# A change to a kernel

A Trainium2 kernel in raw Bass. Each change is traced through the code before it is run; then its result is given, and at the end why.

## The inputs

From the reference program:

~~~python
kernel_name = 'mk_hybrid_d1_jaxref_r8_0edd76'
~~~

The reference program's inputs, by name, type and shape:

~~~text
L0_attn_a_hidden_states: float32 [4, 512, 512]
L0_attn_a_Wqkv: float32 [512, 544]
L0_attn_a_Wo: float32 [512, 512]
L0_attn_b_wq: float32 [512, 4096]
L0_attn_b_wk: float32 [512, 1024]
L0_attn_b_wv: float32 [512, 1024]
L0_attn_b_wo: float32 [4096, 512]
L0_ffn_c1_w: float32 [16, 512]
L0_ffn_c2_w: float32 [1792, 16]
L0_ffn_w1: float32 [1792, 512]
L0_ffn_w2t: float32 [1792, 512]
~~~

## The kernel

This version passes the check below. Parts that the changes do not touch are left out, as marked.

~~~python
from contextlib import ExitStack
import concourse.bass as bass
import numpy as np
from concourse import mybir
F32 = mybir.dt.float32
F32R = mybir.dt.float32r
BF16 = mybir.dt.bfloat16
ALU = mybir.AluOpType
ACT = mybir.ActivationFunctionType
AX = mybir.AxisListType
P = 128
NB, S, D = 4, 512, 512
DT = D // P
ST = S // P
TOK = NB * S
LN_EPS = 1e-5
INTER, SPARSE, RANK = 1792, 32, 16
IT = INTER // P
CH = 256
NCH = INTER // CH
CBLK = 2 * CH // SPARSE
CROWS = 96
def f32(ap):
    return ap.bitcast(F32)
# ... lines 25 to 31 left out
    def __init__(self, e, sem, before=0):
        self.e, self.sem, self.before, self.n = e, sem, before, 0
# ... lines 34 to 37 left out
def ffn(nc, tag, drams, xt, consts, out=None, rank=None):
    c1, c2, w1, w2t = drams
    ident, identb, ones, rev = consts
    with ExitStack() as st:
        sb, ps, sem = sb_in(nc, st), ps_in(nc, st), sem_in(nc)
# ... lines 43 to 50 left out
        zh, zl = (sb(f"{tag}z_{x}", [P, DT, S], F32R) for x in ("high", "low"))
        zf = sb(f"{tag}z", [P, DT, S])
# ... lines 53 to 56 left out
        first = sb(f"{tag}first_max", [P, CBLK], BF16)
# ... lines 58 to 69 left out
        c_in, c_high, c_low = (sem(f"{tag}c_{x}") for x in ("landed", "high_ready", "low_ready"))
        w_in = [sem(f"{tag}w_landed{i}") for i in range(NCH)]
# ... lines 72 to 85 left out
        zh_ready, zl_ready = sem(f"{tag}z_high_ready"), sem(f"{tag}z_low_ready")
# ... lines 87 to 265 left out
            def normalise(it, chain):
                e.wait_ge(y0_ready, of_ln(it, 1) + 1)
                chain(e.scalar_tensor_tensor(tmp[2][:, :], tmp[0][:, :], -0.5, tmp[1][:, :], ALU.mult, ALU.mult))
                chain(e.tensor_tensor(tmp[2][:, :], tmp[2][:, :], tmp[1][:, :], ALU.mult))
                chain(e.scalar_tensor_tensor(tmp[0][:, :], tmp[2][:, :], 1.5, tmp[1][:, :], ALU.add, ALU.mult))
                e.tensor_tensor(zf[:, :, :], zf[:, :, :], tmp[0][:, :].unsqueeze(1).broadcast_to([P, DT, S]),
                                ALU.mult).then_inc(z_ready, 1)
            def low_z(it):
                for d in range(DT):
                    e.wait_ge(zh_ready, of_ln(it, DT) + d + 1)
                    e.tensor_tensor(zl[:, d], zf[:, d], f32(zh[:, d]), ALU.subtract).then_inc(zl_ready, 1)
# ... lines 277 to 348 left out
            def square(it, d):
                if d == 0:
                    aux_done(e, it, "mean")
                if d >= 2:
                    e.wait_ge(sq_added, it * 3 + 1)
                e.activation(tmp[d % 2][:, :], zf[:, d], ACT.Square).then_inc(sq_ready, 1)
# ... lines 355 to 360 left out
            def high_z(it):
                e.wait_ge(z_ready, of_ln(it, 1) + 1)
                if it is not None:
                    e.wait_ge(h_full, it * IT + IT)
                for d in range(DT):
                    e.copy(zh[:, d], zf[:, d]).then_inc(zh_ready, 1)
# ... lines 367 to 414 left out
        def _(e):
            def sum_x(it, chain):
                e.wait_ge(z_ready, it + 1)
                if not first_batch(it):
                    e.wait_ge(acc_added, it - 1)
                here = xt[:, :, bass.ts(batch_after(it), S)]
                chain(e.tensor_tensor(tmp[2][:, :], here[:, 0], here[:, 1], ALU.add))
                chain(e.tensor_tensor(tmp[2][:, :], tmp[2][:, :], here[:, 2], ALU.add))
                e.tensor_tensor(tmp[2][:, :], tmp[2][:, :], here[:, 3], ALU.add).then_inc(x_summed, 1)
            def sum_squares(it, n):
                e.wait_ge(sq_ready, it * DT + n + 2)
                if n:
                    e.wait_ge(sq_added, it * 3 + n)
                e.tensor_tensor(tmp[2][:, :], tmp[0][:, :] if n == 0 else tmp[2][:, :], tmp[(n + 1) % 2][:, :],
                                ALU.add).then_inc(sq_added, 1)
# ... lines 430 to 446 left out
            def low_w1(i):
                e.wait_ge(w1_high, i + 1)
                e.tensor_tensor(w1l[:, 2 * i:2 * i + 2], w1_raw[:, 2 * i:2 * i + 2], f32(w1h[:, 2 * i:2 * i + 2]), ALU.subtract).then_inc(w1_low, 1)
            def low_w2(i):
                e.wait_ge(w2_high, i + 1)
                e.tensor_tensor(w2l[:, 2 * i:2 * i + 2], w2_raw[:, 2 * i:2 * i + 2], f32(w2h[:, 2 * i:2 * i + 2]), ALU.subtract).then_inc(w2_low, 1)
# ... lines 453 to 455 left out
AH, AD = 32, 16
HEADS = AH // 2
KV = 48
R_QHI, R_QLO, R_BIAS, R_MAX, R_QHI2, R_ZERO = 0, 16, 32, 38, 40, 56
HALVES = [slice(0, 64), slice(64, P)]
QUADS = ST * (ST + 1)
# ... lines 462 to 467 stand in the diff
def col_tile(half, j):
    return 32 * ((j + 2 * half) % 4)
def causal_attention(nc, drams, x, tables, xt, consts):
    ident, identb, ones = consts[:3]
    eye_in, ones_in, masks_in, q_rows, k_rows = tables
    wqkv, wo = drams
    with ExitStack() as st:
        sb, ps, sem = sb_in(nc, st), ps_in(nc, st), sem_in(nc, "a_")
        q_dram = nc.dram_tensor("a_q_stacked", [2, 64, HEADS, S], F32).ap()
        k_dram = nc.dram_tensor("a_k_stacked", [P, S], F32).ap()
        o_dram = nc.dram_tensor("a_out_raw", [NB, AH * AD, S], F32).ap()
        sums_dram, inv_dram = (nc.dram_tensor(f"a_exp_{x}", [NB, AH, S], F32).ap() for x in ("sums", "inverses"))
# ... lines 480 to 482 left out
        woh, wol = (sb(f"a_wo_{x}", [P, DT, D], F32R) for x in ("high", "low"))
# ... lines 484 to 491 left out
        zh, zl = (sb(f"a_z_{x}", [P, DT, S], F32R) for x in ("high", "low"))
        zf = sb("a_z", [P, DT, S])
        tmp = [sb(f"a_ln_tmp{i}", [P, S]) for i in range(3)]
        pf = sb("a_probs", [P, 8, S])
        ot = sb("a_out", [P, 2, 2, 4, P])
# ... lines 497 to 499 left out
        with ExitStack() as early:
            wo_raw = sb_in(nc, early)("a_wo_raw", [P, DT, D])
        at, inv = sb("a_out_tile", [P, DT, S]), sb("a_out_inverse", [P, DT, S])
        sums = sb("a_sums_tile", [P, AH * S // P])
        ath, atl = (sb(f"a_out_{x}", [P, DT, S], F32R) for x in ("high", "low"))
        mx = sb("a_max", [P, 2, AH])
        mh, ml = (kxh[0:AH, n * 2 * P:(n + 1) * 2 * P].rearrange("p (a q) -> p a q", a=2) for n in range(2))
        work = [ps(f"a_work{i}", [P, S]) for i in range(WORK)]
        sbank = [ps(f"a_scores{i}", [P, S]) for i in range(SCORE)]
        obank = [ps(f"a_o_sum{i}", [P, S]) for i in range(2)]
        work_full, work_free = [[sem(f"work_{x}{i}") for i in range(WORK)] for x in ("full", "free")]
        scores_full, exp_done, pv_done, o_copied = sem("scores_full"), sem("exp_done"), sem("pv_done"), sem("o_copied")
        m_high, m_low, m_landed = sem("m_high"), sem("m_low"), [sem(f"m_landed{i}") for i in range(2)]
        kv_high, kv_low, vt_copied, k_landed = sem("kv_high"), sem("kv_low"), sem("vt_copied"), sem("k_landed")
# ... lines 514 to 519 stand in the diff
        o_stored, sums_landed = [sem(f"o_stored{i}") for i in range(2)], sem("sums_landed")
        inv_ready, inv_stored, out_landed = sem("inv_ready"), sem("inv_stored"), [sem(f"out_landed{m}") for m in range(DT)]
# ... lines 522 to 569 stand in the diff
                    if b or s:
                        yield "pv", *divmod(b * QUADS + s - 1, QUADS)
# ... lines 572 to 581 stand in the diff
                for half in range(2):
                    use["max", *step, half] = len(use)
            if kind == "small":
                use[tuple(step)] = len(use)
        def place(*key):
            n = use[key]
            return n % WORK, n // WORK + 1
        def wait(e, sem, value):
            if value > 0:
# ... lines 591 to 596 stand in the diff
            def three(out, w, z, first, last):
                for n, (a, c) in enumerate([(w[0], z[0]), (w[0], z[1]), (w[1], z[0])]):
                    mm = e.matmul(out, a, c, start=first and n == 0, stop=last and n == 2)
                return mm
            def small(kind, b, i):
                k, n = place(kind, b, i)
                bank, full = work[k], work_full[k]
                wait(e, work_free[k], n - 1)
# ... lines 605 to 612 stand in the diff
                                      start=d == 0, stop=d == DT - 1)
                elif kind in ("mean", "var"):
                    if kind == "mean":
# ... lines 616 to 618 left out
                    mm = e.matmul(bank[:, :], ones[:, :], tmp[2][:, :], start=True, stop=True)
                elif kind in ("KV", "Q"):
# ... lines 621 to 623 left out
                    e.wait_ge(zl_ready, (b + 1) * DT)
                    w = (wkvh, wkvl) if kind == "KV" else [x[:, :, i * P:(i + 1) * P] for x in (wh, wl)]
                    out = bank[0:KV, :] if kind == "KV" else bank[:, :]
                    for d in range(DT):
# ... lines 628 to 633 stand in the diff
                elif kind == "mT":
                    done = [place("max", b, i, MAX_PAIRS[i] - 1 - r // 2, 1 - r % 2) for r in range(WORK)]
                    for bank_k, count in done:
                        e.wait_ge(work_free[bank_k], count)
                    mm = e.transpose(bank[0:AH, 0:P], mx[:, i % 2, :], ident[:, :])
# ... lines 639 to 647 stand in the diff
                    e.wait_ge(q_landed[t], 16 * (b + 1))
                    e.wait_ge(k_landed, 96 * (b + 1))
                    if b == 0 and t == 0:
                        e.wait_ge(masks_ready, 3)
                n, nh, q = (t + 1) * P, heads_in(t), slice(t * P, (t + 1) * P)
                places = [place("max", b, t, i, half) for half in range(2)]
# ... lines 654 to 659 left out
                for c in range(2):
                    for half, rows in enumerate(HALVES):
# ... lines 662 to 664 left out
                        if c == 1:
                            mm.then_inc(work_full[places[half][0]], 1)
            def scores(b, p):
                qt, kt, j = pair_of(p)
# ... lines 669 to 679 left out
                for c in range(2) if diagonal else ():
                    for half, rows in enumerate(HALVES):
                        bank = banks[half][:, :].rearrange("p (h q) -> p h q", h=4)
                        cols = slice(0, 64) if c == 0 else slice(0, P)
# ... lines 684 to 687 left out
            def weigh(b, s):
                qt, kt, j = pair_of(2 * s)
                if kt == 0:
                    wait(e, o_copied, 2 * (b * ST + qt))
# ... lines 692 to 697 left out
            for kind, *step in plan():
                if kind == "small":
                    small(*step)
                elif kind == "max":
                    max_scores(*step)
                elif kind == "scores":
# ... lines 704 to 710 stand in the diff
            e.wait_ge(exp_done, NB * UNITS_A)
            for m in range(DT):
# ... lines 713 to 722 stand in the diff
        def _(e):
            def small(kind, b, i):
                k, n = place(kind, b, i)
                bank, full, free = work[k], work_full[k], work_free[k]
                if kind == "mean":
                    e.wait_ge(full, n)
                    wait(e, zl_ready, b * DT)
                    for d in range(DT):
                        e.tensor_tensor(zf[:, d], xt[:, d, b * S:(b + 1) * S], bank[:, :], ALU.subtract).then_inc(centred, 1)
                    e.wait_ge(centred, (b + 1) * DT)
                    e.sem_inc(free, 1)
                elif kind == "var":
                    e.wait_ge(full, n)
                    e.tensor_scalar(tmp[0][:, :], bank[:, :], LN_EPS, None, ALU.add).then_inc(free, 1)
                elif kind == "KV":
                    e.wait_ge(kv_high, b + 1)
                    e.scalar_tensor_tensor(kxl[32:KV, :], bank[32:KV, :], AD ** -0.5, f32(kxh[32:KV, :]), ALU.mult,
                                           ALU.subtract).then_inc(kv_low, 1)
                    e.wait_ge(kv_low, b + 1)
                    e.sem_inc(free, 1)
                elif kind == "Q":
                    e.wait_ge(q_high, b * DT + i + 1)
                    e.tensor_tensor(qsl[:, i % 2], bank[:, :], f32(qsh[:, i % 2]), ALU.subtract).then_inc(q_low, 1)
                    e.wait_ge(q_low, b * DT + i + 1)
                    e.sem_inc(free, 1)
                elif kind == "mT":
                    e.wait_ge(m_high, b * ST + i + 1)
                    e.scalar_tensor_tensor(ml[:, i % 2], bank[0:AH, 0:P], -1.0, f32(mh[:, i % 2]), ALU.mult,
# ... lines 751 to 760 stand in the diff
                    k, n = place("max", b, t, i, half)
                    if i == 0 and half == 0:
                        wait(e, m_high, b * ST + t - 1)
                    e.wait_ge(work_full[k], n)
                    bank = work[k][:, 0:nh * (t + 1) * P].rearrange("p (h k) -> p h k", h=nh)
                    to = HEADS * half + nh * i
                    e.tensor_reduce(mx[:, t % 2, to:to + nh], bank, AX.X, ALU.max).then_inc(work_free[k], 1)
            def inverse_std(b, chain):
                e.wait_ge(seeded, b + 1)
                chain(e.scalar_tensor_tensor(tmp[2][:, :], tmp[0][:, :], -0.5, tmp[1][:, :], ALU.mult, ALU.mult))
                chain(e.tensor_tensor(tmp[2][:, :], tmp[2][:, :], tmp[1][:, :], ALU.mult))
                chain(e.scalar_tensor_tensor(tmp[0][:, :], tmp[2][:, :], 1.5, tmp[1][:, :], ALU.add, ALU.mult))
            def normalise(b, d):
                e.tensor_tensor(zf[:, d], zf[:, d], tmp[0][:, :], ALU.mult).then_inc(z_ready, 1)
            def low_weights(i, lo, raw, hi):
                e.wait_ge(w_high, i + 1)
                e.tensor_tensor(lo, raw, f32(hi), ALU.subtract).then_inc(w_low, 1)
            def invert_sums(b):
# ... lines 779 to 785 stand in the diff
                    small(*step)
                    if step == ["mean", 0, 0]:
# ... lines 788 to 818 stand in the diff
            def small(kind, b, i):
                k, n = place(kind, b, i)
                bank, full, free = work[k], work_full[k], work_free[k]
                if kind == "var":
                    e.wait_ge(free, n)
# ... lines 824 to 826 left out
                elif kind == "KV":
                    e.wait_ge(full, n)
                    wait(e, k_landed, 96 * b)
                    e.copy(vt[:, :], bank[0:AD, :]).then_inc(vt_copied, 1)
                    e.activation(kxh[32:KV, :], bank[32:KV, :], ACT.Copy, scale=AD ** -0.5).then_inc(kv_high, 1)
# ... lines 832 to 845 left out
            def square(b, d):
                e.wait_ge(centred, b * DT + d + 1)
                if b and d >= 2:
                    e.wait_ge(sq_added, 3 * (b - 1) + 1)
                to = tmp[d % 2][:, :] if b else pf[:, d]
                e.activation(to, zf[:, d], ACT.Square).then_inc(sq_ready, 1)
            def high_z(b, d):
                e.wait_ge(z_ready, b * DT + d + 1)
                e.copy(zh[:, d], zf[:, d]).then_inc(zh_ready, 1)
            def exps(b, p):
                g = b * QUADS + p // 2
                for half in range(2):
# ... lines 858 to 861 left out
                    e.activation(pf[:, u % 8], sbank[u % SCORE][:, :], ACT.Exp).then_inc(exp_done, 1)
            def copy_out(b, s):
                qt, kt, j = pair_of(2 * s + 1)
                if kt == qt and j == 3:
                    e.wait_ge(pv_done, b * QUADS + s + 1)
# ... lines 867 to 878 stand in the diff
                    if step == ["mean", 0, 0]:
                        for d in range(DT):
                            square(0, d)
                        e.wait_ge(w_in, 16)
# ... lines 883 to 916 stand in the diff
                chain = Chain(e, pool_step, 2 * (b - 1))
                e.wait_ge(z_ready, b * DT)
                e.wait_ge(x_in[b], 16)
                here = xt[:, :, b * S:(b + 1) * S]
                chain(e.tensor_tensor(tmp[2][:, :], here[:, 0], here[:, 1], ALU.add))
                chain(e.tensor_tensor(tmp[2][:, :], tmp[2][:, :], here[:, 2], ALU.add))
                e.tensor_tensor(tmp[2][:, :], tmp[2][:, :], here[:, 3], ALU.add).then_inc(x_summed, 1)
            def sum_squares(b, n):
                e.wait_ge(sq_ready, b * DT + n + 2)
                if n:
                    e.wait_ge(sq_added, 3 * (b - 1) + n)
                e.tensor_tensor(tmp[2][:, :], tmp[0][:, :] if n == 0 else tmp[2][:, :], tmp[(n + 1) % 2][:, :],
                                ALU.add).then_inc(sq_added, 1)
# ... lines 930 to 941 stand in the diff
                e.memset(v[:, :, AD:], 1.0).then_inc(cleared, 1)
            e.wait_ge(masks_landed, 16)
            e.tensor_copy(eyes[:, :, :], masks_raw[:, 0:2]).then_inc(masks_ready, 1)
            for n, to in ((2, below), (4, above)):
# ... lines 946 to 971 stand in the diff
                e.wait_ge(kv_low, b + 1)
                wait(e, scores_full, (b - 1) * UNITS_A)
                for rows in HALVES:
                    for row, part in ((R_QHI, kxh), (R_QLO, kxh), (R_QHI2, kxl)):
                        r = rows.start + row
                        e.dma_start(f32(keys[b % 2][r:r + AD, :]), f32(part[32:KV, :])).then_inc(k_landed, 16)
            def send_queries(b, m):
# ... lines 979 to 983 left out
                for row, part in ((R_QHI, qsh), (R_QLO, qsl), (R_QHI2, qsh)):
                    to = q_dram[half, row:row + AD, head:head + 8, :].rearrange("d h t -> h d t")
                    e.dma_start(to, f32(part[:, m % 2])).then_inc(q_stored[m % 2], 16)
# ... lines 987 to 994 left out
            def send_max(b, t):
                par = t % 2
                e.wait_ge(m_low, b * ST + t + 1)
                for half in range(2):
                    for row, part in ((R_MAX, mh), (R_MAX + 1, ml)):
# ... lines 1000 to 1020 stand in the diff
                wait(e, inv_stored, 16 * b)
                e.dma_start(sums[:, :], sums_dram[b].rearrange("h (c q) -> (h c) q", c=ST)).then_inc(sums_landed, 16)
            def store_inverses(b):
                e.wait_ge(inv_ready, b + 1)
                e.dma_start(inv_dram[b].rearrange("h (c q) -> (h c) q", c=ST), sums[:, :]).then_inc(inv_stored, 16)
            def load_out(b, m):
                if m == 0:
                    e.wait_ge(wo_low, 1)
                    e.wait_ge(inv_stored, 16 * (b + 1))
                wait(e, at_low, (b - 1) * DT + m + 1)
                e.dma_start(at[:, m], o_dram[b, m * P:(m + 1) * P, :]).then_inc(out_landed[m], 16)
# ... lines 1032 to 1052 stand in the diff
            for m in range(DT):
                send_queries(0, m)
            queries_stored(0)
# ... lines 1056 to 1097 stand in the diff
SM_SCALE = HD ** -0.5
HALF = HD // 2
UNITS = 2 * GRP
BELOW_ALL = -3.0e38
def window_attention(nc, drams, xt, consts, tables):
    ident, ones = consts[0], consts[2]
    wq, wk, wv, wo = drams
    with ExitStack() as st:
        sb, ps, sem = sb_in(nc, st), ps_in(nc, st), sem_in(nc)
# ... lines 1107 to 1109 left out
        woh, wol = (sb(f"wo_{x}", [P, GRP, D], F32R) for x in ("high", "low"))
        wq_raw, wkv_raw = sb("wq_raw", [P, DT, 2 * HD]), sb("wkv_raw", [P, 2, DT, HD])
        wo_raw = sb("wo_raw", [P, GRP, D])
# ... lines 1113 to 1122 left out
        with ExitStack() as early:
            sbe = sb_in(nc, early)
            zf, sq = sbe("y_centred", [P, 2, DT, S]), sbe("y_squares", [P, DT, S])
# ... lines 1126 to 1137 left out
            sem(f"b_ln_{n}") for n in ("mean", "centred", "squared", "summed", "var_read", "seed", "z", "yh", "yl"))
        act_step, dve_step = sem("b_act_step"), sem("b_dve_step")
        tables_in = sem("b_tables_landed")
        raw_in = {n: sem(f"b_{n}_raw_landed") for n in ("wo", "wkv", "wq")}
        w_high, w_low = ({n: sem(f"b_{n}_{x}_ready") for n in ("wo", "wkv", "wq")} for x in ("high", "low"))
# ... lines 1143 to 1161 left out
        def groups(e, before, body, after=None):
# ... lines 1163 to 1215 left out
            def three(out, w, z, first, last, **kw):
                for n, (a, b) in enumerate([(w[0], z[0]), (w[0], z[1]), (w[1], z[0])]):
                    mm = e.matmul(out, a, b, start=first and n == 0, stop=last and n == 2, **kw)
                return mm
# ... lines 1220 to 1342 left out
            def normalise(it, n, chain):
                e.wait_ge(exp_done, (it * UNITS + n + 1) * ST)
                chain(e.reciprocal(share[:, n % 2], total[:, n % 2]))
                for t in range(ST):
                    part = probs[:, n % 2, t, (P if t == 0 else 0):]
                    last = e.tensor_scalar(part, part, share[:, n % 2, t:t + 1], None, ALU.mult)
                last.then_inc(p_ready, 1)
# ... lines 1350 to 1367 left out
            def low_out(it, u):
                e.wait_ge(o_high, it * UNITS + u + 1)
                slot = u // GRP, u % GRP
                e.tensor_tensor(ol[:, slot[0], slot[1]], obank[:, :], f32(oh[:, slot[0], slot[1]]), ALU.subtract)\
                    .then_inc(o_low, 1)
# ... lines 1373 to 1419 left out
            def square(pair, half):
                for d in range(DT):
                    n = (pair * 2 + half) * DT + d
                    e.wait_ge(ln_centred, n + 1)
                    if half:
                        e.wait_ge(ln_summed, n + 1 - DT)
                    e.activation(sq[:, d], zf[:, half, d], ACT.Square).then_inc(ln_squared, 1)
# ... lines 1427 to 1564 left out
    for row, part in ((1, -high * pos), (4, -low * pos)):
# ... lines 1566 to 1581 left out
    after = np.where(k > q, -1.0e30, 0.0).astype(np.float32)
    masks = np.stack([np.tile(m[r], (2, 1)) for m in (eye, after, after.T) for r in HALVES], axis=1)
    q_rows, k_rows = alibi_rows()
# ... lines 1585 to 1593 left out
    for row in range(0, CROWS, 32):
# ... lines 1595 to 1604 left out
        ident, ones = sb("ident", [P, P]), sb("ones", [P, P])
        consts = ident, sb("identb", [P, P], BF16), ones, sb("rankb", [P, SPARSE], BF16)
        xt = st.enter_context(nc.sbuf_tensor("xt", [P, DT, TOK], F32))
# ... lines 1608 to 1633 left out
~~~

## The check

Each version is built for the chip and then run in the instruction-level simulator with its race detector on. The run must end, and the outputs must be finite and agree with the reference within bounds. A version can fail by a data race, a semaphore race, a deadlock, NaN or inf, wrong values, a read of memory that it has not written, or a refusal by the build. The simulator fills memory that was never written with NaN and refuses most reads of bytes that still belong to an earlier tile. The race detector takes semaphore waits and drains, with what follows from them, as order. Queue order serves between TensorE's matmuls and transposes, except in the row-tile case below; on another engine it does not order a compute instruction's write after an earlier compute instruction's read, whatever the distance. It also counts as data races, when nothing orders them, two engines on one PSUM bank and 32-partition quadrant, reads included; two matmuls from different row tiles of one tiling mode into one bank and quadrant; and two Pool instructions in which different Q7 cores both read or both write the same 16 partitions, the cores being counted from each operand's start partition. A wait on an engine's compute instruction covers its earlier compute instructions. Most reads of SBUF or PSUM bytes last written under another tensor's name are refused, padding included.

## Change 1, to the kernel above

~~~diff
--- before.py
+++ after.py
@@ -462,6 +462,7 @@
 UNITS_A = 4 * QUADS
 WORK, SCORE = 3, 3
 OUT_DMAS = 11
+EARLY = S - P
 def pair_of(p):
     qt = max(t for t in range(ST) if 2 * t * (t + 1) <= p)
     return (qt, *divmod(p - 2 * qt * (qt + 1), 4))
@@ -514,6 +515,7 @@
         q_high, q_low, q_stored = sem("q_high"), sem("q_low"), [sem(f"q_stored{i}") for i in range(2)]
         q_landed = [sem(f"q_landed{t}") for t in range(ST)]
         x_in = [sem(f"x_landed{b}") for b in range(NB)]
+        x_first, ones_landed, eye_landed = [sem(f"x_first_landed{d}") for d in range(DT)], sem("ones_landed"), sem("eye_landed")
         x_summed, sq_ready, sq_added, centred = sem("x_summed"), sem("sq_ready"), sem("sq_added"), sem("centred")
         seeded, z_ready, zh_ready, zl_ready = sem("seed"), sem("z_ready"), sem("zh_ready"), sem("zl_ready")
         pool_step, act_step, dve_step = sem("pool_step"), sem("act_step"), sem("dve_step")
@@ -522,48 +524,49 @@
         at_ready, at_high, at_low = sem("at_ready"), sem("at_high"), sem("at_low")
         tail_ready_odd, tail_low_odd, tail_full = sem("tail_ready_odd"), sem("tail_low_odd"), sem("tail_full")
         masks_landed, k_rows_back = sem("masks_landed"), sem("k_rows_back")
-        consts_in, w_in, wo_in, k_rows_in, q_rows_in = (
-            sem(f"{x}_in") for x in ("consts", "w", "wo", "k_rows", "q_rows"))
+        w_in, wo_in, k_rows_in, q_rows_in = (sem(f"{x}_in") for x in ("w", "wo", "k_rows", "q_rows"))
         cleared, masks_ready, w_high, w_low, wo_high, wo_low = (
             sem(x) for x in ("cleared", "masks_ready", "w_high", "w_low", "wo_high", "wo_low"))
         MAX_PAIRS = [4, 8, 16, 16]
-        SEARCH = {0: (2, 4), 1: (2, 4), 2: (2, 4), 3: (2, 4), 4: (3, 3), 5: (3, 3), 6: (3, 3), 7: (3, 3), 8: (3, 2),
-                  9: (3, 2), 14: (4, 2), 15: (4, 2), 16: (5, 3), 17: (5, 3), 18: (5, 2)}
-        OPENS = {4: ("mT", 2), 9: ("Vt", 0), 10: ("mT", 3), 16: ("mT", 4), 19: ("mT", 5)}
-        CLOSES = {0: ("mean", 0), 3: ("var", 0), 7: ("KV", 0), 8: ("Q", 0), 9: ("Q", 1), 10: ("Q", 2), 11: ("Q", 3),
-                  12: ("Wo", 0), 13: ("Wo", 1), 14: ("Wo", 2), 15: ("Wo", 3)}
+        SEARCH = {0: (2, 2), 1: (2, 2), 2: (2, 2), 3: (3, 3), 4: (3, 2), 5: (3, 2), 6: (3, 3), 7: (3, 2), 8: (3, 2),
+                  9: (3, 2), 10: (4, 2), 11: (4, 2), 12: (5, 2), 13: (5, 2), 14: (5, 2), 15: (5, 2), 16: (6, 2),
+                  17: (6, 3), 18: (6, 2), 19: (6, 3)}
+        SEARCH_FIRST = SEARCH | {0: (1, 4), 1: (1, 4)} | {s: (2, 4) for s in range(2, 6)} | {s: (3, 4) for s in range(6, 10)}
+        OPENS = {3: ("mT", 2), 4: ("Vt", 0), 10: ("mT", 3), 13: ("mT", 4), 17: ("mT", 5)}
+        CLOSES = {0: ("KV", 0), 2: ("Q", 0), 3: ("Q", 1), 5: ("Q", 2), 7: ("Q", 3), 9: ("Wo", 0), 11: ("Wo", 1),
+                  12: ("mean", 0), 13: ("Wo", 2), 14: ("Wo", 3), 15: ("var", 0)}
         def of_batch(b, kind, i):
             if kind == "Wo":
                 return (kind, b - 1, i) if b else None
             if kind == "mT":
                 return (kind, b + i // ST, i % ST) if b + i // ST < NB else None
-            return (kind, b + 1, i) if b + 1 < NB else None
-        def searches(b, s, part):
-            if s not in SEARCH:
-                return
-            t, n = SEARCH[s]
-            if b + t // ST >= NB:
-                return
-            done = sum(k for r, (u, k) in SEARCH.items() if u == t and r < s)
-            for i in range(n * part // 4, n * (part + 1) // 4):
-                yield "max", b + t // ST, t % ST, done + i
+            ahead = 2 if kind in ("mean", "var") else 1
+            return (kind, b + ahead, i) if b + ahead < NB else None
         def plan():
+            done = {}
+            def searches(b, s, part):
+                t, n = (SEARCH if b else SEARCH_FIRST).get(s, (0, 0))
+                tile = b + t // ST, t % ST
+                if tile[0] < NB:
+                    for _ in range(n * part // 4, n * (part + 1) // 4):
+                        done[tile] = done.get(tile, 0) + 1
+                        yield "max", *tile, done[tile] - 1
             yield "small", "mean", 0, 0
             yield "small", "var", 0, 0
             yield "small", "KV", 0, 0
             yield "small", "Vt", 0, 0
             for m in range(DT):
                 yield "small", "Q", 0, m
-            for t in range(2):
-                for i in range(MAX_PAIRS[t]):
-                    yield "max", 0, t, i
-                yield "small", "mT", 0, t
+            yield "small", "mean", 1, 0
+            yield "small", "var", 1, 0
+            for i in range(MAX_PAIRS[0]):
+                yield "max", 0, 0, i
+            yield "small", "mT", 0, 0
             for b in range(NB):
                 for s in range(QUADS):
-                    yield "slot", b, s
-                    for small in (OPENS.get(s),):
-                        if small and of_batch(b, *small):
-                            yield "small", *of_batch(b, *small)
+                    small = OPENS.get(s)
+                    if small and of_batch(b, *small) and not (b == 0 and small == ("mT", 2)):
+                        yield "small", *of_batch(b, *small)
                     yield from searches(b, s, 0)
                     yield "scores", b, 2 * s
                     yield from searches(b, s, 1)
@@ -572,10 +575,14 @@
                     yield from searches(b, s, 2)
                     yield "scores", b, 2 * s + 1
                     yield from searches(b, s, 3)
-                    for small in (CLOSES.get(s),):
-                        if small and of_batch(b, *small):
-                            yield "small", *of_batch(b, *small)
+                    if b == 0 and s in (1, 5):
+                        yield "small", "mT", 0, 1 if s == 1 else 2
+                    small = CLOSES.get(s)
+                    if small and of_batch(b, *small):
+                        yield "small", *of_batch(b, *small)
             yield "pv", NB - 1, QUADS - 1
+            for d in range(DT):
+                yield "small", "WoA", NB - 1, d
         use = {}
         for kind, *step in plan():
             if kind == "max":
@@ -591,6 +598,24 @@
                 e.wait_ge(sem, value)
         def heads_in(t):
             return 4 if t == 0 else 2 if t == 1 else 1
+        def store_out(e, b, qt, half):
+            par, q = qt % 2, slice(qt * P, (qt + 1) * P)
+            e.wait_ge(o_copied, b * 2 * ST + qt * 2 + half + 1)
+            for j in range(4):
+                row, first = col_tile(half, j), (HEADS * half + 4 * j)
+                to = o_dram[b, first * AD:(first + 4) * AD, q].rearrange("(h d) q -> d h q", d=AD)
+                e.dma_start(to, ot[row:row + AD, par, half]).then_inc(o_stored[par], 16)
+            if b == NB - 1:
+                e.wait_ge(inv_stored, 16 * (NB - 1))
+                to = sums[AH * qt + HEADS * half:AH * qt + HEADS * (half + 1), :]
+            else:
+                to = sums_dram[b, HEADS * half:HEADS * (half + 1), q]
+            if half:
+                for c in range(2):
+                    e.dma_start(to[8 - 8 * c:16 - 8 * c], ot[64 * c + AD:64 * (c + 1):32, par, half])\
+                        .then_inc(o_stored[par], 16)
+            else:
+                e.dma_start(to, ot[AD::32, par, half]).then_inc(o_stored[par], 16)
         block = st.enter_context(nc.Block())
         @block.tensor
         def _(e):
@@ -605,8 +630,9 @@
                 if kind in ("mean", "var") and b == 0:
                     for d in range(DT):
                         if kind == "mean" and d == 0:
-                            e.wait_ge(x_in[0], 16)
-                            e.wait_ge(consts_in, 32)
+                            e.wait_ge(ones_landed, 16)
+                        if kind == "mean":
+                            e.wait_ge(x_first[d], 16)
                         if kind == "var":
                             e.wait_ge(sq_ready, d + 1)
                         mm = e.matmul(bank[:, :], ones[:, :], xt[:, d, 0:S] if kind == "mean" else pf[:, d],
@@ -628,6 +654,7 @@
                         mm = three(out, [x[:, d, :] for x in w], [z[:, d, :] for z in (zh, zl)], d == 0, d == DT - 1)
                 elif kind == "Vt":
                     e.wait_ge(vt_copied, b + 1)
+                    e.wait_ge(eye_landed, 16)
                     for t in range(ST):
                         mm = e.matmul(bank[:, t * AD:(t + 1) * AD], vt[:, t * P:(t + 1) * P], ident[0:AD, 0:AD], start=True,
                                       stop=True)
@@ -639,9 +666,10 @@
                 else:
                     e.wait_ge(at_low, (b + 1) * DT)
                     e.wait_ge(wo_low, 1)
+                    cols = slice(0, EARLY) if kind == "WoA" else slice(0, S)
                     for m in range(DT):
-                        mm = three(bank[:, :], [x[:, m, i * P:(i + 1) * P] for x in (woh, wol)],
-                                   [x[:, m, :] for x in (ath, atl)], m == 0, m == DT - 1)
+                        mm = three(bank[:, cols], [x[:, m, i * P:(i + 1) * P] for x in (woh, wol)],
+                                   [x[:, m, cols] for x in (ath, atl)], m == 0, m == DT - 1)
                 mm.then_inc(full, 1)
             def max_scores(b, t, i):
                 if i == 0:
@@ -704,7 +732,7 @@
                     scores(*step)
                 elif kind == "pv":
                     weigh(*step)
-            tail = [*(x[:, :] for x in work), sbank[0][:, :]]
+            tail = [x[:, 0:P] for x in (*work, sbank[0])]
             for k, bank in enumerate(work):
                 uses = [n for n in use.values() if n % WORK == k]
                 e.wait_ge(work_free[k], len(uses))
@@ -713,10 +741,10 @@
                 if m % 2:
                     e.wait_ge(tail_low_odd, m // 2 + 1)
                 else:
-                    e.wait_ge(at_low, (NB - 1) * DT + m // 2 + 1)
+                    e.wait_ge(at_low, NB * DT + m // 2 + 1)
                 for d in range(DT):
                     mm = three(tail[d], [x[:, m, d * P:(d + 1) * P] for x in (woh, wol)],
-                               [x[:, m, :] for x in (ath, atl)], m == 0, m == DT - 1)
+                               [x[:, m, EARLY:] for x in (ath, atl)], m == 0, m == DT - 1)
                     if m == DT - 1:
                         mm.then_inc(tail_full, 1)
         @block.vector
@@ -751,10 +779,11 @@
                                            ALU.subtract).then_inc(m_low, 1)
                     e.wait_ge(m_low, b * ST + i + 1)
                     e.sem_inc(free, 1)
-                elif kind == "Wo":
+                elif kind in ("Wo", "WoA"):
                     e.wait_ge(full, n)
-                    here = xt[:, i, b * S:(b + 1) * S]
-                    e.tensor_tensor(here, here, bank[:, :], ALU.add).then_inc(free, 1)
+                    n = S if kind == "Wo" else EARLY
+                    here = xt[:, i, b * S:b * S + n]
+                    e.tensor_tensor(here, here, bank[:, 0:n], ALU.add).then_inc(free, 1)
             def find_max(b, t, i):
                 nh = heads_in(t)
                 for half in range(2):
@@ -779,7 +808,7 @@
                 e.wait_ge(sums_landed, 16 * (b + 1))
                 e.reciprocal(sums[:, :], sums[:, :]).then_inc(inv_ready, 1)
             chain = Chain(e, dve_step)
-            e.wait_ge(consts_in, 32)
+            e.wait_ge(eye_landed, 16)
             e.tensor_copy(identb[:, :], ident[:, :])
             for kind, *step in plan():
                 if kind == "small":
@@ -788,31 +817,41 @@
                         low_weights(0, wl[:, :, :], w_raw[:, :, 0:NQ], wh[:, :, :])
                         low_weights(1, wkvl[:, :, 0:AD], w_raw[:, :, NQ + AD:], wkvh[:, :, 0:AD])
                         low_weights(2, wkvl[:, :, 32:KV], w_raw[:, :, NQ:NQ + AD], wkvh[:, :, 32:KV])
+                    if step in (["var", 0, 0], ["var", 1, 0]):
+                        inverse_std(step[1], chain)
+                        for d in range(DT):
+                            normalise(step[1], d)
                     if step == ["var", 0, 0]:
-                        inverse_std(0, chain)
-                        for d in range(DT):
-                            normalise(0, d)
+                        for d in range(1, DT, 2):
+                            e.wait_ge(zh_ready, d + 1)
+                            e.tensor_tensor(zl[:, d], zf[:, d], f32(zh[:, d]), ALU.subtract).then_inc(zl_ready, 1)
                 elif kind == "max":
                     find_max(*step)
                 elif kind == "scores":
                     b, p = step
-                    if b + 1 < NB and p == 9:
-                        inverse_std(b + 1, chain)
-                    if b + 1 < NB and p in (10, 11):
-                        normalise(b + 1, 2 * p - 20)
-                        normalise(b + 1, 2 * p - 19)
-                    if b and p == 8:
+                    if b + 2 < NB and p == 32:
+                        inverse_std(b + 2, chain)
+                    if b + 2 < NB and p in (33, 34):
+                        normalise(b + 2, 2 * p - 66)
+                        normalise(b + 2, 2 * p - 65)
+                    if b and p == 6:
                         invert_sums(b - 1)
-            invert_sums(NB - 1)
+                    if b == NB - 1 and p == 28:
+                        e.wait_ge(o_stored[0], 16 * OUT_DMAS * 2 * NB)
+                        e.wait_ge(o_stored[1], 16 * OUT_DMAS * (2 * NB - 1))
+                        e.reciprocal(sums[0:96, :], sums[0:96, :]).then_inc(inv_ready, 1)
+            e.wait_ge(o_stored[1], 16 * OUT_DMAS * 2 * NB)
+            e.reciprocal(sums[96:, :], sums[96:, :]).then_inc(inv_ready, 1)
             for m in range(1, DT, 2):
-                e.wait_ge(out_landed[m], 32 * NB)
-                e.tensor_tensor(at[:, m], at[:, m], inv[:, m], ALU.mult).then_inc(tail_ready_odd, 1)
-                e.wait_ge(at_high, (NB - 1) * DT + m + 1)
-                e.tensor_tensor(atl[:, m], at[:, m], f32(ath[:, m]), ALU.subtract).then_inc(tail_low_odd, 1)
+                e.wait_ge(out_landed[m], 32 * (NB - 1) + 96)
+                e.tensor_tensor(at[:, m, EARLY:], at[:, m, EARLY:], inv[:, m, EARLY:], ALU.mult).then_inc(tail_ready_odd, 1)
+                e.wait_ge(at_high, NB * DT + m + 1)
+                e.tensor_tensor(atl[:, m, EARLY:], at[:, m, EARLY:], f32(ath[:, m, EARLY:]), ALU.subtract)\
+                    .then_inc(tail_low_odd, 1)
             for d, bank in enumerate([*work, sbank[0]]):
-                here = xt[:, d, (NB - 1) * S:]
+                here = xt[:, d, (NB - 1) * S + EARLY:]
                 e.wait_ge(tail_full, d + 1)
-                e.tensor_tensor(here, here, bank[:, :], ALU.add)
+                e.tensor_tensor(here, here, bank[:, 0:P], ALU.add)
         @block.scalar
         def _(e):
             e.preload_act_table_set("natural_log_exp_and_others")
@@ -867,12 +906,12 @@
                     wait(e, o_stored[qt % 2], 16 * OUT_DMAS * (b * 2 + qt // 2))
                     for half in range(2):
                         e.copy(ot[:, qt % 2, half], obank[half][:, :].rearrange("p (h q) -> p h q", h=4)).then_inc(o_copied, 1)
-            def high_out(b, m):
+            def high_out(b, m, cols=slice(0, S)):
                 e.wait_ge(at_ready, b * DT + m + 1)
                 if b and m == 0:
                     k, n = place("Wo", b - 1, DT - 1)
                     e.wait_ge(work_full[k], n)
-                e.copy(ath[:, m], at[:, m]).then_inc(at_high, 1)
+                e.copy(ath[:, m, cols], at[:, m, cols]).then_inc(at_high, 1)
             for kind, *step in plan():
                 if kind == "small":
                     small(*step)
@@ -883,34 +922,37 @@
                         e.copy(wh[:, :, :], w_raw[:, :, 0:NQ]).then_inc(w_high, 1)
                         e.copy(wkvh[:, :, 0:AD], w_raw[:, :, NQ + AD:]).then_inc(w_high, 1)
                         e.copy(wkvh[:, :, 32:KV], w_raw[:, :, NQ:NQ + AD]).then_inc(w_high, 1)
-                    if step == ["var", 0, 0]:
+                    if step == ["mean", 1, 0]:
                         for d in range(DT):
-                            high_z(0, d)
+                            square(1, d)
+                    if step in (["var", 0, 0], ["var", 1, 0]):
+                        for d in range(DT):
+                            high_z(step[1], d)
                 elif kind == "scores":
                     b, p = step
                     exps(b, p)
-                    if b + 1 < NB and p in (2, 3):
-                        square(b + 1, 2 * p - 4)
-                        square(b + 1, 2 * p - 3)
-                    if b + 1 < NB and p in (11, 12):
-                        high_z(b + 1, 2 * p - 22)
-                        high_z(b + 1, 2 * p - 21)
-                    if b and 16 <= p < 16 + DT:
-                        high_out(b - 1, p - 16)
-                    if b == 0 and p == 16:
+                    if b + 2 < NB and p in (26, 27):
+                        square(b + 2, 2 * p - 52)
+                        square(b + 2, 2 * p - 51)
+                    if b + 2 < NB and p in (34, 35):
+                        high_z(b + 2, 2 * p - 68)
+                        high_z(b + 2, 2 * p - 67)
+                    if b and 12 <= p < 12 + DT:
+                        high_out(b - 1, p - 12)
+                    if b == 0 and p == 10:
                         e.wait_ge(wo_in, 16)
                         e.copy(woh[:, :, :], wo_raw[:, :, :]).then_inc(wo_high, 1)
                 elif kind == "pv":
                     copy_out(*step)
+            store_out(e, NB - 1, 3, 1)
+            for m in range(DT):
+                high_out(NB - 1, m, slice(0, EARLY))
             for m in range(DT):
                 if m % 2:
                     e.wait_ge(tail_ready_odd, m // 2 + 1)
                 else:
-                    e.wait_ge(at_ready, (NB - 1) * DT + m // 2 + 1)
-                if m == 0:
-                    k, n = place("Wo", NB - 2, DT - 1)
-                    e.wait_ge(work_full[k], n)
-                e.copy(ath[:, m], at[:, m]).then_inc(at_high, 1)
+                    e.wait_ge(at_ready, NB * DT + m // 2 + 1)
+                e.copy(ath[:, m, EARLY:], at[:, m, EARLY:]).then_inc(at_high, 1)
         @block.gpsimd
         def _(e):
             def sum_x(b):
@@ -930,12 +972,18 @@
             def low_z(b, d):
                 e.wait_ge(zh_ready, b * DT + d + 1)
                 e.tensor_tensor(zl[:, d], zf[:, d], f32(zh[:, d]), ALU.subtract).then_inc(zl_ready, 1)
-            def out_tile(b, m):
-                e.wait_ge(out_landed[m], 32 * (b + 1))
-                e.tensor_tensor(at[:, m], at[:, m], inv[:, m], ALU.mult).then_inc(at_ready, 1)
-            def low_out(b, m):
-                e.wait_ge(at_high, b * DT + m + 1)
-                e.tensor_tensor(atl[:, m], at[:, m], f32(ath[:, m]), ALU.subtract).then_inc(at_low, 1)
+            def out_tile(b, m, landed, cols=slice(0, S)):
+                e.wait_ge(out_landed[m], landed)
+                e.tensor_tensor(at[:, m, cols], at[:, m, cols], inv[:, m, cols], ALU.mult).then_inc(at_ready, 1)
+            def low_out(n, m, cols=slice(0, S)):
+                e.wait_ge(at_high, n)
+                e.tensor_tensor(atl[:, m, cols], at[:, m, cols], f32(ath[:, m, cols]), ALU.subtract).then_inc(at_low, 1)
+            def layernorm(b):
+                sum_x(b)
+                for n in range(3):
+                    sum_squares(b, n)
+                for d in range(DT):
+                    low_z(b, d)
             for w in (wkvh, wkvl):
                 e.memset(f32(w[:, :, AD:32]), 0.0).then_inc(cleared, 1)
             for v in values:
@@ -946,26 +994,27 @@
                 for c in range(2):
                     mm = e.tensor_copy(to[:, c], masks_raw[:, n + c:n + c + 1].broadcast_to([P, 4, P]))
                 mm.then_inc(masks_ready, 1)
-            for d in range(DT):
+            for d in range(0, DT, 2):
                 low_z(0, d)
-            for b in range(NB):
-                if b + 1 < NB:
-                    sum_x(b + 1)
-                    for n in range(3):
-                        sum_squares(b + 1, n)
-                    for d in range(DT):
-                        low_z(b + 1, d)
-                if b == 0:
-                    e.wait_ge(wo_high, 1)
-                    e.tensor_tensor(wol[:, :, :], wo_raw[:, :, :], f32(woh[:, :, :]), ALU.subtract).then_inc(wo_low, 1)
-                else:
-                    for m in range(DT):
-                        out_tile(b - 1, m)
-                    for m in range(DT):
-                        low_out(b - 1, m)
+            layernorm(1)
+            e.wait_ge(wo_high, 1)
+            e.tensor_tensor(wol[:, :, :], wo_raw[:, :, :], f32(woh[:, :, :]), ALU.subtract).then_inc(wo_low, 1)
+            layernorm(2)
+            for b in range(1, NB):
+                for m in range(DT):
+                    out_tile(b - 1, m, 32 * b)
+                for m in range(DT):
+                    low_out((b - 1) * DT + m + 1, m)
+                if b + 2 < NB:
+                    layernorm(b + 2)
+            early, late = slice(0, EARLY), slice(EARLY, S)
+            for m in range(DT):
+                out_tile(NB - 1, m, 32 * (NB - 1) + 64, early)
+            for m in range(DT):
+                low_out((NB - 1) * DT + m + 1, m, early)
             for m in range(0, DT, 2):
-                out_tile(NB - 1, m)
-                low_out(NB - 1, m)
+                out_tile(NB - 1, m, 32 * (NB - 1) + 96, late)
+                low_out(NB * DT + m + 1, m, late)
         @block.sync
         def _(e):
             def send_keys(b):
@@ -1000,21 +1049,6 @@
                         r = 64 * half + row
                         e.dma_start(f32(qa[r:r + 1, :, t * P:(t + 1) * P]), f32(part[half * HEADS:(half + 1) * HEADS, par, :]))\
                             .then_inc(m_landed[par], 16)
-            def store_out(b, qt):
-                par, q = qt % 2, slice(qt * P, (qt + 1) * P)
-                for half in range(2):
-                    e.wait_ge(o_copied, b * 2 * ST + qt * 2 + half + 1)
-                    for j in range(4):
-                        row, first = col_tile(half, j), (HEADS * half + 4 * j)
-                        to = o_dram[b, first * AD:(first + 4) * AD, q].rearrange("(h d) q -> d h q", d=AD)
-                        e.dma_start(to, ot[row:row + AD, par, half]).then_inc(o_stored[par], 16)
-                    turned = sums_dram[b, HEADS * half:HEADS * (half + 1), q].rearrange("(j h) q -> j h q", j=4)
-                    if half:
-                        for c in range(2):
-                            e.dma_start(turned[2 - 2 * c:4 - 2 * c], ot[64 * c + AD:64 * (c + 1):32, par, half])\
-                                .then_inc(o_stored[par], 16)
-                    else:
-                        e.dma_start(turned, ot[AD::32, par, half]).then_inc(o_stored[par], 16)
             def load_sums(b):
                 for k in range(2):
                     e.wait_ge(o_stored[k], 16 * OUT_DMAS * 2 * (b + 1))
@@ -1032,21 +1066,31 @@
                 heads = P // AD
                 e.dma_start(inv[:, m], inv_dram[b, heads * m:heads * (m + 1)].unsqueeze(1).broadcast_to([heads, AD, S]))\
                     .then_inc(out_landed[m], 16)
-            e.dma_start(xt[:, :, 0:S], x[:, :, 0:S]).then_inc(x_in[0], 16)
-            e.dma_start(ones[:, :], ones_in).then_inc(consts_in, 16)
-            e.dma_start(ident[:, :], eye_in).then_inc(consts_in, 16)
+            def load_x(b):
+                here = slice(b * S, (b + 1) * S)
+                e.dma_start(xt[:, :, here], x[:, :, here]).then_inc(x_in[b], 16)
+            def load_last(qts):
+                first, last = qts[0] * P, (qts[-1] + 1) * P
+                for m in range(DT):
+                    e.dma_start(at[:, m, first:last], o_dram[NB - 1, m * P:(m + 1) * P, first:last]).then_inc(out_landed[m], 16)
+                    heads = P // AD
+                    for qt in qts:
+                        part = sums[AH * qt + heads * m:AH * qt + heads * (m + 1), :]
+                        e.dma_start(inv[:, m, qt * P:(qt + 1) * P], part.unsqueeze(1).broadcast_to([heads, AD, P]))\
+                            .then_inc(out_landed[m], 16)
+            e.dma_start(ones[:, :], ones_in).then_inc(ones_landed, 16)
+            for d in range(DT):
+                e.dma_start(xt[:, d, 0:S], x[:, d, 0:S]).then_inc(x_first[d], 16)
+            e.dma_start(k_dram, k_rows).then_inc(k_rows_in, 16)
             e.dma_start(w_raw[:, :, :], wqkv.rearrange("(t p) n -> p t n", p=P)).then_inc(w_in, 16)
+            e.dma_start(ident[:, :], eye_in).then_inc(eye_landed, 16)
             e.dma_start(masks_raw[:, :, :], masks_in).then_inc(masks_landed, 16)
-            e.dma_start(k_dram, k_rows).then_inc(k_rows_in, 16)
             e.dma_start(q_dram[:, R_BIAS:R_QHI2], q_rows[:, 0:8]).then_inc(q_rows_in, 16)
             e.dma_start(q_dram[:, R_ZERO:64], q_rows[:, 8:16]).then_inc(q_rows_in, 16)
-            for b in range(1, NB):
-                here = slice(b * S, (b + 1) * S)
-                e.dma_start(xt[:, :, here], x[:, :, here]).then_inc(x_in[b], 16)
-            e.dma_start(wo_raw[:, :, :], wo.rearrange("(t p) n -> p t n", p=P)).then_inc(wo_in, 16)
             e.wait_ge(k_rows_in, 16)
             for k in keys:
                 e.dma_start(f32(k[:, :]), k_dram).then_inc(k_rows_back, 16)
+            load_x(1)
             e.wait_ge(k_rows_back, 32)
             send_keys(0)
             e.wait_ge(q_rows_in, 32)
@@ -1056,42 +1100,62 @@
             e.wait_ge(masks_ready, 3)
             for t in range(ST):
                 load_queries(0, t)
+            e.dma_start(wo_raw[:, :, :], wo.rearrange("(t p) n -> p t n", p=P)).then_inc(wo_in, 16)
             send_max(0, 0)
-            send_max(0, 1)
+            load_x(2)
             for b in range(NB):
                 more = b + 1 < NB
                 if b:
-                    store_out(b - 1, 3)
+                    for half in range(2):
+                        store_out(e, b - 1, 3, half)
                     load_sums(b - 1)
-                store_out(b, 0)
+                if more:
+                    send_keys(b + 1)
+                if b == 0:
+                    send_max(0, 1)
+                if b == NB - 1:
+                    store_inverses(b - 1)
+                for half in range(2):
+                    store_out(e, b, 0, half)
+                if 0 < b < NB - 1:
+                    store_inverses(b - 1)
+                if more:
+                    send_queries(b + 1, 0)
                 if b:
-                    store_inverses(b - 1)
-                send_max(b, 2)
+                    send_max(b, 2)
+                if more:
+                    send_queries(b + 1, 1)
+                if b == 0:
+                    send_max(0, 2)
                 for m in range(DT) if b else ():
                     load_out(b - 1, m)
-                store_out(b, 1)
-                if more:
-                    send_keys(b + 1)
-                    send_queries(b + 1, 0)
-                    send_queries(b + 1, 1)
-                send_max(b, 3)
                 if more:
                     send_queries(b + 1, 2)
+                for half in range(2):
+                    store_out(e, b, 1, half)
+                if more:
                     send_queries(b + 1, 3)
                     queries_stored(b + 1)
                     load_queries(b + 1, 0)
                     load_queries(b + 1, 1)
-                store_out(b, 2)
+                send_max(b, 3)
+                if b == 0:
+                    load_x(3)
                 if more:
                     load_queries(b + 1, 2)
+                for half in range(2):
+                    store_out(e, b, 2, half)
+                if more:
                     send_max(b + 1, 0)
                     send_max(b + 1, 1)
                     load_queries(b + 1, 3)
-            store_out(NB - 1, 3)
-            load_sums(NB - 1)
-            store_inverses(NB - 1)
+            e.wait_ge(inv_ready, NB)
             for m in range(DT):
-                load_out(NB - 1, m)
+                e.wait_ge(at_low, (NB - 2) * DT + m + 1)
+            load_last([0, 1, 2])
+            store_out(e, NB - 1, 3, 0)
+            e.wait_ge(inv_ready, NB + 1)
+            load_last([3])
 QH, KVH, HD = 32, 8, 128
 GRP = QH // KVH
 WINDOW = 128
~~~

### Trace

**Step 1, hunks in order.**
- EARLY = 384.
- New semaphores x_first[4], ones_landed and eye_landed. consts_in goes.
- SEARCH, OPENS, CLOSES and plan() are rewritten: mean/var run two batches ahead, mT(0,1) and mT(0,2) move into slots, and WoA is added.
- store_out takes an engine and a half; batch 3 writes its sums into SBUF `sums`.
- PE: waits, column-limited WoA, tail banks of 128 columns.
- DVE: WoA, odd zl of batch 0, inverse_std/normalise at p=32..34, split reciprocals, tail on late columns.
- ACT: squares, high_z and high_out moved; it issues store_out(3,3,1).
- Pool: layernorm(b), early and late tiles.
- Sync: reordered loads and load_last.

**Step 2, search counts.** MAX_PAIRS is 4, 8, 16, 16. SEARCH t=4 at slots 10–11 gives 4, and t=5 at 12–15 gives 8. t=6 at 16–19 gives 2+3+2+3=10, plus t=2 at slots 0–2 giving 6: 16 in all. t=3 at 3–9 gives 3+2+2+3+2+2+2=16. SEARCH_FIRST gives t=1: 8, t=2: 16, t=3: 16. `n * part // 4` telescopes to n. Each mT follows its last search: slot 3 after 2, 10 after 9, 13 after 11, 17 after 15; batch 0 at the ends of slots 1 and 5.

**Step 3, does mx get overwritten too early?** find_max waits `m_high, b * ST + t - 1`. Tile (1,0) starts at slot 10 and needs 3 (mT(0,2), slot 5). (1,1) at slot 12 needs 4 (slot 10). (1,2) at slot 16 needs 5 (slot 13). (1,3) at slot 3 needs 6 (slot 17). No wait points forward.

**Step 4, prologue loads.** x_in[0] is never raised now. The batch 0 mean waits x_first[0..3], and DVE reads xt after `full`, so it is covered. sum_x asks x_in[b] for b≥1 only. Vt waits eye_landed, and mT follows it on the PE queue. ones is waited before the first matmul.

**Step 5, single zf/zh/zl with LN two ahead.** In batch b, mean(b+2) at slot 12 makes DVE wait `zl_ready, (b+2)*DT`, so batch b+1 has read zf. high_z(b+2) follows var at slot 15, and its `full` covers KV and Q(b+1) at slots 0–7. Batch 0: Pool does d=0,2 and DVE d=1,3, four in all. Can Pool's batch 1 increments fill the count of 4? They need z_ready≥5, issued by DVE after its own two subtractions. No.

**Step 6, tmp.** square(1,0) writes tmp[0] after centred≥5, behind normalise(0) on DVE. sum_x(b) waits z_ready 4b. Pool's sq_added counts stay 3(b-1)+n, and layernorm runs for 1, 2, 3 in order.

**Step 7, deadlock in batch 1.** ACT p=12 waits at_ready; Pool waits out_landed 32; sync must reach load_out(0). Before that come load_sums(0), send_keys(2) (KV at slot 0), store_out(1,0) (slot 2), store_inverses(0) (DVE p=6, slot 3), send_queries(2,0) (slot 2), send_max(1,2) (mT at slot 3) and send_queries(2,1) (slot 3). All precede slot 6. In batch 0, send_max(0,1) sits behind send_keys(1), which needs slot 0; scores of qt=1 start at slot 2. send_max(0,2) needs slot 5, used at slot 6. load_queries(1,0) needs Q at slot 7, used at slot 10. Pool passes wo_high from p=10, then mean(2) at slot 12. No cycle.

**Step 8, q_dram reuse.** send_queries(b+1,0) now follows store_out(b,0). Is load_queries(b,3) finished reading q_dram? PE first waits q_landed[3] at the slot 3 search, while Q(b+1,0) closes slot 2, so q_low alone does not order it. Formerly store_out(b,1) came before send_queries(b+1,0) and could supply the order. The opening lines of send_queries (979–983) are left out; a q_landed wait there would close this. It stays open, with no verdict from it.

**Step 9, keys.** send_keys(b+1) waits scores_full 80b, meaning all of batch b-1, the previous user of that parity. kxh is guarded by `wait(e, k_landed, 96 * b)`.

**Step 10, sums layout in batch 3.** Rows are 32·qt+head. Half 0: partitions 16, 48, 80, 112 are j=0..3. Half 1: col_tile gives 64, 96, 0, 32; c=0 takes partitions 16, 48 (j=2,3) into to[8:16], and c=1 takes j=0,1 into to[0:8]. Correct. Shapes [8,128] against [2,4,128] differ, as inv [128,512] against [8,16,512] already do in load_out, with equal counts and order. DMAs per qt: 5+6=11=OUT_DMAS. Overwriting sums waits inv_stored 48, reached by store_inverses(2), issued before store_out(3,0).

**Step 11, o_stored from two queues.** DVE at p=28 waits 8·176 on parity 0 and 7·176 on parity 1. Could qt=3 pieces fill the seventh? Sync's half comes after inv_ready 4. ACT's half comes after copy_out's own wait of 16·11·7. Both follow the full 1232. The final wait of 1408 takes everything.

**Step 12, last loads.** inv_ready: 3, then 4 at p=28, then 5. load_last([0,1,2]) adds 4·16=64: 96+64=160, Pool's value. load_last([3]) adds 32: 192=32·3+96. It is issued after inv_ready 5, hence after DVE finished WoA, hence after Pool passed 160 for every m; no mixing. Overwriting at waits at_low 9..12.

**Step 13, tail counters.** at_ready is 13..16 early, 17 and 18 late. at_high is 17..20 in m order: Pool asks 17, 19 and DVE 18, 20. at_low is 17, 18, matching PE's `NB * DT + m//2 + 1`. WoA waits at_low 16, needing nothing after DVE's loop. ath is guarded by place("Wo",2,3). Tail banks wait for every work_free, WoA included, and for exp_done. Columns 0:384 and 384:512 cover xt once. Reciprocals start at partitions 0 and 96.

**Step 14, weighing.** Every printed count and order closes. The riskiest new access is the write of batch 3's sums into the shared tile, closed by `e.wait_ge(inv_stored, 16 * (NB - 1))`. The unseen head of send_queries leaves a possible DRAM race as the main doubt. A pass is forecast.

Verdict before the run: it passes the check (chance of passing: 75 in 100).

### Result

The version passed the check.

## Why change 1 passed

A near version deadlocked:

~~~text
DeadlockException: Deadlock detected!
simulate(): machine quiescent with 29 timeline(s) still parked — deadlock:
  core 0 I-3438: parked on SemWait { wait: SyncWait { sync_type: semaphore, id: 112, ant_name: Some("a_m_landed0"), wait_mode: sem_ge_imm, wait_value: Some(512), wait_reg: None }, receive_overhead_ns: 12 }
  core 0 I-4902: parked on SemWait { wait: SyncWait { sync_type: semaphore, id: 102, ant_name: Some("a_work_full2"), wait_mode: sem_ge_imm, wait_value: Some(130), wait_reg: None }, receive_overhead_ns: 7 }
[cut]
~~~

From that version to this one:

~~~diff
--- before.py
+++ after.py
@@ -1114,7 +1114,9 @@
                 if b == 0:
                     send_max(0, 1)
+                if b == NB - 1:
+                    store_inverses(b - 1)
                 for half in range(2):
                     store_out(e, b, 0, half)
-                if b:
+                if 0 < b < NB - 1:
                     store_inverses(b - 1)
                 if more:
~~~

The easiest place to break is batch 3's reuse of `sums`. In `store_out`, `if b == NB - 1:` runs `e.wait_ge(inv_stored, 16 * (NB - 1))`, a wait for 48, because the tile still feeds the DMA of batch 2's inverses. Only `store_inverses` raises `inv_stored`, by 16 a batch, and it is issued from the same sync queue. The passing version runs `if b == NB - 1: store_inverses(b - 1)` before `store_out(e, b, 0, half)`. The third increment is therefore already issued, and DVE supplies `inv_ready` 3 at p == 6 without needing that store.

The near version placed `store_inverses(2)` after `store_out(e, 3, 0, half)`. Sync would stop at 48 with 32 reached, and the missing 16 stood behind it on its own queue. The message fits: `a_m_landed0` is parked at 512. Each `send_max` adds 4 × 16 = 64, so 512 is the eighth even tile, `send_max(3, 2)`, which follows that point on sync. `a_work_full2` is likely a consumer of the stalled TensorE. The sync wait itself is in the cut part.

The deciding rule comes from the code: a queue cannot pass a wait whose only remaining increment it issues later.

On a chip. No chip run of this version is shown, and a pass in the simulator leaves that open.

The trace in hindsight. Step 10 decided it: it named the wait for `inv_stored` 48 and that `store_inverses(2)` is "issued before store_out(3,0)". Step 7 walked sync's order for batches 0 and 1 only, so batch 3 rests on step 10.

Step 1 is loose on one point: mT(0,2) already stood in a slot (the old `OPENS` had it at 4) and only moves to the end of slot 5; of the two, only mT(0,1) moves from the prologue into a slot.

Step 8 is false for batch 0: "PE first waits q_landed[3] at the slot 3 search" holds for b ≥ 1, but `SEARCH_FIRST` puts tile 3 of batch 0 at slots 6 to 9. Its doubt rested on the left-out head of `send_queries`. The pass shows that the race detector found no `q_dram` race; which line orders it is not printed. The other counts hold on recounting, among them 16 searches, 11 DMAs, 1232, 160 and 192.

To carry over. When a reused buffer gains a wait on a DMA's completion, check for the last batch that no DMA that must raise that semaphore is issued behind the wait on the same queue.
